# RWKV time mixing followed by a top-two mixture of experts

A Trainium2 kernel in raw Bass for eight cores, and a series of changes to it. Each change is traced through the code, then its result is given.

Each core handles one sequence of 2048 tokens: a main block runs time mixing in four chunks of 512 tokens, routes each token to two of 16 choices, and runs 15 experts plus a shared path. Each engine has its own instruction stream, and the `Done` counters `s_pe`, `s_dv` and `s_sc` together with the DMA semaphores order the streams. In `slots`, a placed choice gets row `ef * CAP + rk` of `xg_d`, and an unplaced one gets a spill row at or above `NS`; gpsimd scatters the normalised rows there and later gathers the expert results from `yr_d`. After the main block, a loop guarded by `nc.If(most > CAP)` serves the ranks at or above `CAP` in `PASSES - 1` passes, ordered by `nc.all_engine_barrier()` and by `landed`, which waits on a DMA semaphore, clears it and then meets a barrier.

## The inputs

The reference program's inputs, by name, type and shape, before any split over the cores:

~~~text
L0_attn_x: float32 [8, 2048, 1024]
L0_attn_time_decay: float32 [1024]
L0_attn_time_first: float32 [1024]
L0_attn_time_mix_k: float32 [1, 1, 1024]
L0_attn_time_mix_v: float32 [1, 1, 1024]
L0_attn_time_mix_r: float32 [1, 1, 1024]
L0_attn_W_key: float32 [1024, 1024]
L0_attn_W_value: float32 [1024, 1024]
L0_attn_W_receptance: float32 [1024, 1024]
L0_attn_W_output: float32 [1024, 1024]
L0_ffn_router_w: float32 [1024, 16]
L0_ffn_router_bias: float32 [16]
L0_ffn_expert_gate_w: float32 [15, 1024, 512]
L0_ffn_expert_up_w: float32 [15, 1024, 512]
L0_ffn_expert_down_w: float32 [15, 512, 1024]
L0_ffn_conv_w: float32 [512, 1024, 3]
L0_ffn_shared_up_w: float32 [1024, 512]
L0_ffn_shared_down_w: float32 [512, 1024]
~~~

## The kernel

This version passes the check below. Parts that the changes do not touch are left out, as marked.

~~~python
import numpy as np
import concourse.bass as bass
import concourse.mybir as mybir
from concourse.bass_utils import run_bass_kernel_spmd
from contextlib import ExitStack
F32 = mybir.dt.float32
BF16 = mybir.dt.bfloat16
I32 = mybir.dt.int32
U32 = mybir.dt.uint32
AF = mybir.ActivationFunctionType
OP = mybir.AluOpType
AX = mybir.AxisListType
B, T, C = 8, 2048, 1024
CC = 8
NT = T // 128
NCH = 4
NE = 15
I = 512
ICC = 4
EPS = 1e-5
CAP = 320
NS = NE * CAP
PASSES = -(-T // CAP)
TOKTILES = [(o, min(128, CAP - o)) for o in range(0, CAP, 128)]
S_LAST = NCH - 1
NZ = -(-NS // 512)
class Done:
    def __init__(self, sem, ms, px):
        self.sem, self.ms, self.px, self.v = sem, ms, px, 0
    def __call__(self, inst, key=None):
        inst.then_inc(self.sem, 1)
        self.v += 1
        if key is not None:
            self.ms[self.px + ":" + key] = self.v
def build_one(ms, rec):
    nc = bass.Bass("TRN2", target_bir_lowering=False)
    def MS(key):
        return 1 if rec else ms[key]
    def dram(name, shape, dt=F32, kind="ExternalInput"):
        return nc.dram_tensor(name, shape, dt, kind=kind)
    x_d = dram("x", [T, C])
    wk_d, wv_d, wr_d, wo_d = (dram(n, [C, C]) for n in ("wk", "wv", "wr", "wo"))
    par_d = dram("par", [128, 40])
    cst_d = dram("cst", [128, 48])
    tri_d = dram("tri", [128, 256])
    gw_d = dram("gw", [NE, C, I])
    uw_d = dram("uw", [NE, C, I])
    dw_d = dram("dw", [NE, I, C])
# ... lines 49 to 53 left out
    ln2_d = dram("ln2_d", [T, C], BF16, "Internal")
    xg_d = dram("xg_d", [NS + 2 * T, C], BF16, "Internal")
    yr_d = dram("yr_d", [NS + T, C], F32, "Internal")
    out_d = dram("out", [T, C], F32, "ExternalOutput")
    BASE = 16512
    pos = [BASE]
    def place(name, shape, dt, off=None):
        n = int(np.prod(shape[1:])) * (2 if dt == BF16 else 4)
        if off is None:
            off = pos[0]
            pos[0] += -(-n // 32) * 32
        return nc.alloc_sbuf_tensor_at(name, shape, dt, offset=off), off
# ... lines 66 to 108 left out
    ssum, _ = place("ssum", [128, 4], F32)
    okt, _ = place("okt", [128, NT, 2], F32)
    kpt, _ = place("kpt", [128, NT, 2], F32)
    slt, _ = place("slt", [128, NT, 2], F32)
    ef, _ = place("ef", [128, NT, 2], F32)
    rk, _ = place("rk", [128, NT, 2], F32)
    wraw, _ = place("wraw", [128, NT, 2], F32)
    wm, _ = place("wm", [128, NT, 2], F32)
    idx, _ = place("idx", [128, 2, NT], I32)
    sidx1, _ = place("sidx1", [128, NT], I32)
    flg, _ = place("flg", [128, 1], F32)
    flg_i, _ = place("flg_i", [128, 1], I32)
    assert pos[0] <= 212863, pos[0]
    wsl = [place(f"wsl{j}", [128, 4096], BF16, o_a + 8192 * j)[0] for j in range(6)]
    wsl += [place(f"wsl{6 + j}", [128, 4096], BF16, o_m1 + 8192 * j)[0] for j in range(3)]
    xgT = [place(f"xgT{j}", [128, CC, CAP], BF16, o_b + 5120 * j)[0] for j in range(3)]
    cwS, _ = place("cwS", [128, 24, I], BF16, o_m0)
    suS, _ = place("suS", [128, CC, I], BF16, o_lt)
# ... lines 127 to 130 left out
    ysb = [place(f"ysb{j}", [128, C], F32, o_x1 + 4096 * j)[0] for j in range(2)]
    hE = [place(f"hE{j}", [128, ICC, CAP], BF16, o_x1 + 8192 + 4096 * j)[0] for j in range(2)]
    fx = [place(f"fx{j}", [128, C], F32, o_a + 12288 * j)[0] for j in range(4)]
    fy = [[place(f"fy{j}_{c}", [128, C], F32, o_a + 12288 * j + 4096 * (c + 1))[0] for c in range(2)]
# ... lines 135 to 139 left out
    U = lambda cc: par[:, cc:cc + 1]
    TM = lambda b, cc: par[:, 16 + 8 * b + cc:17 + 8 * b + cc]
    IOTA = cst[:, 0:16]
    RB = cst[:, 16:32]
    TOK = cst[:, 32:48]
    TRI = tri[:, 0:128]
    ONES = tri[:, 128:256]
    cur = lnT[:, :, 16:528]
    prev = lnT[:, :, 15:527]
    def slot_view(m):
        if m % 3 == 2:
            return wsl[m % 9].rearrange("p (k o) -> p k o", k=ICC)
        return wsl[m % 9].rearrange("p (k o) -> p k o", k=CC)
    def w_src(m):
        return (gw_d, uw_d, dw_d)[m % 3][m // 3].rearrange("(k p) o -> p k o", p=128)
    with ExitStack() as st:
        sem = lambda n: st.enter_context(nc.semaphore(n))
        ps = st.enter_context(nc.psum_tensor("ps", [128, 8, 512], F32))
# ... lines 158 to 171 left out
        s_xgt = [sem(f"s_xgt{i}") for i in range(3)]
        s_ls = [sem(f"s_ls{i}") for i in range(2)]
        s_ys = [sem(f"s_ys{i}") for i in range(2)]
        s_fx = [sem(f"s_fx{i}") for i in range(4)]
        s_fy = [sem(f"s_fy{i}") for i in range(4)]
        s_out = [sem(f"s_out{i}") for i in range(4)]
        s_z = sem("s_z")
        s_fg, s_fs = sem("s_fg"), sem("s_fs")
        PE, DV, SC = Done(s_pe, ms, "t"), Done(s_dv, ms, "v"), Done(s_sc, ms, "s")
        blocks = [("S", 0), ("S", 1)] + [("E", e) for e in range(NE)] + [("S", 2), ("S", 3)]
        gu = {}
        for b in blocks:
            for ic in range(ICC):
                gu[(b, ic)] = len(gu)
        ftiles_after = {(("S", 3), 0): [0, 1], (("S", 3), 1): [2, 3], (("S", 3), 2): [4, 5],
                        (("S", 3), 3): list(range(6, 16))}
        def ytile(e, j):
            return e * len(TOKTILES) + j
        def slots(v, gs, first, settle):
            n = gs.stop - gs.start
            tokb = TOK[:, gs].unsqueeze(2).broadcast_to([128, n, 2])
            DV(v.tensor_scalar(okt[:, gs, :], rk[:, gs, :], CAP - 0.5, None, OP.is_lt))
            if not first:
                settle()
                DV(v.scalar_tensor_tensor(okt[:, gs, :], rk[:, gs, :], -0.5, okt[:, gs, :], OP.is_gt, OP.mult))
            DV(v.tensor_scalar(kpt[:, gs, :], ef[:, gs, :], NE - 0.5, None, OP.is_gt))
            DV(v.scalar_tensor_tensor(slt[:, gs, :], ef[:, gs, :], float(CAP), rk[:, gs, :], OP.mult, OP.add))
            settle()
            DV(v.tensor_tensor(slt[:, gs, :], slt[:, gs, :], tokb, OP.subtract))
            if first:
                DV(v.tensor_tensor(wm[:, gs, :], kpt[:, gs, :], okt[:, gs, :], OP.max))
                settle()
            DV(v.scalar_tensor_tensor(okt[:, gs, :], kpt[:, gs, :], 0.5, okt[:, gs, :], OP.is_lt, OP.mult))
            settle()
            DV(v.tensor_tensor(slt[:, gs, :], slt[:, gs, :], okt[:, gs, :], OP.mult))
            DV(v.tensor_tensor(wm[:, gs, :], wraw[:, gs, :], wm[:, gs, :] if first else okt[:, gs, :], OP.mult))
            settle()
            DV(v.tensor_tensor(idx[:, :, gs].rearrange("p c t -> p t c"), slt[:, gs, :], tokb, OP.add))
            DV(v.scalar_tensor_tensor(kpt[:, gs, 1:2], okt[:, gs, 1:2], float(-T), slt[:, gs, 1:2], OP.mult, OP.add))
            settle()
            DV(v.scalar_tensor_tensor(sidx1[:, gs].unsqueeze(2), kpt[:, gs, 1:2], float(T), tokb[:, :, 1:2],
                                      OP.add, OP.add))
        main = ExitStack()
        blk = main.enter_context(nc.Block())
        @blk.tensor
        def _(t):
            def unit(s, d):
                n = 8 * s + d
                for b, key in enumerate(("k", "v", "r")):
                    if d % 4 == 0 and s == 0:
                        t.wait_ge(s_w[b][d // 4], 16)
                    if d == 0:
                        t.wait_ge(s_dv, MS(f"v:x{key}{s}"))
                    if n >= 2:
                        if b == 0:
                            t.wait_ge(s_sc, MS(f"s:e{n - 2}"))
                        elif b == 1:
                            t.wait_ge(s_dv, MS(f"v:ev{n - 2}"))
                        else:
                            t.wait_ge(s_dv, MS(f"v:y{n - 2}"))
                    for kc in range(CC):
                        mm = t.matmul(ps[:, 2 * b + n % 2, :], wqkv[:, b, kc, 128 * d:128 * (d + 1)],
                                      mix[s % 2][:, b, kc, :], start=(kc == 0), stop=(kc == CC - 1))
                    PE(mm, f"{key}{n}")
            def wo_tile(g):
                c, i = g // 4, g % 4
                if g == 0:
                    t.wait_ge(s_wo, 16)
                if i == 0:
                    t.wait_ge(s_dv, MS(f"v:y{8 * c + 7}"))
                    if c >= 1:
                        t.wait_ge(s_dv, MS(f"v:rkf{c - 1}"))
                else:
                    t.wait_ge(s_dv, MS(f"v:x1_{g - 1}"))
                for h in range(2):
# ... lines 247 to 250 left out
            def logits(c):
                if c == 0:
                    t.wait_ge(s_rw, 16 * 3)
                t.wait_ge(s_dv, MS(f"v:x1_{4 * c + 3}"))
                for i in range(4):
                    t.wait_ge(s_l2t[i], 16 * (c + 1))
                    for kc in range(CC):
                        mm = t.matmul(ps[:, 6, 16 * i:16 * (i + 1)], ln2T[:, kc, 128 * i:128 * (i + 1)],
                                      rwS[:, kc, :], start=(kc == 0), stop=(kc == CC - 1))
                PE(mm, f"lg{c}")
            def ranks(c):
                t.wait_ge(s_dv, MS(f"v:oh{c}"))
                for i in range(4):
                    for j in range(i):
                        t.matmul(ps[:, 7, 16 * i:16 * (i + 1)], ONES, ohb[:, j, :], start=(j == 0), stop=False)
                    t.matmul(ps[:, 7, 16 * i:16 * (i + 1)], TRI, ohb[:, i, :], start=(i == 0), stop=True)
                for j in range(4):
                    mm = t.matmul(ps[:, 7, 64:80], ONES, ohb[:, j, :], start=(j == 0), stop=(j == 3))
                PE(mm, f"rk{c}")
            def gate_up(b, ic):
# ... lines 271 to 277 left out
                elif n == 2:
                    t.wait_ge(s_dv, MS("v:y31"))
                else:
                    t.wait_ge(s_dv, MS(f"v:h{n - 3}"))
                osl = slice(128 * ic, 128 * (ic + 1))
                if kind == "S":
# ... lines 284 to 299 left out
                    PE(mm, f"u{n}")
                else:
                    if ic == 0:
                        t.wait_ge(s_xgt[q % 3], 16 * (q // 3 + 1))
                    for j, (bank, key) in enumerate(((pg, "g"), (pu, "u"))):
# ... lines 305 to 307 left out
                        for kc in range(CC):
                            mm = t.matmul(ps[:, bank, 0:CAP], slot_view(m)[:, kc, osl], xgT[q % 3][:, kc, :],
                                          start=(kc == 0), stop=(kc == CC - 1))
                        PE(mm, f"{key}{n}")
            def down(e):
# ... lines 313 to 315 left out
                for j, (o, w) in enumerate(TOKTILES):
                    q = ytile(e, j)
                    for h in range(2):
                        if q == 0:
                            t.wait_ge(s_dv, MS(f"v:rkf{S_LAST}"))
                        elif h == 0:
                            t.wait_ge(s_sc, MS(f"s:y{q - 1}"))
                        else:
                            t.wait_ge(s_dv, MS(f"v:yo{q - 1}"))
                        for kc in range(ICC):
# ... lines 326 to 329 left out
            def final(g):
                c, i = g // 4, g % 4
                if g == 0:
                    t.wait_ge(s_sd, 16)
                    t.wait_ge(s_sc, MS(f"s:y{ytile(NE - 1, len(TOKTILES) - 1)}"))
                    t.wait_ge(s_dv, MS(f"v:yo{ytile(NE - 1, len(TOKTILES) - 1)}"))
                else:
                    t.wait_ge(s_dv, MS(f"v:fa{g - 1}"))
                t.wait_ge(s_dv, MS(f"v:h{gu[(('S', c), ICC - 1)]}"))
# ... lines 339 to 363 left out
            for b in blocks[1:]:
                for ic in range(ICC):
                    gate_up(b, ic)
                    if ic == 1 and late is not None:
                        down(late)
                        late = None
# ... lines 370 to 374 left out
        def _(v):
            def diff(s):
                if s >= 2:
                    v.wait_ge(s_pe, MS(f"t:r{8 * (s - 1) - 1}"))
                for i in range(4):
                    v.wait_ge(s_lt[i], 16 * (s + 1))
                DV(v.tensor_tensor(mix[s % 2][:, 2], cur, prev, OP.subtract), f"diff{s}")
            def mixadd(s, b):
                v.wait_ge(s_sc, MS(f"s:mx{s}_{b}"))
                DV(v.tensor_tensor(mix[s % 2][:, b], mix[s % 2][:, b], prev, OP.add), f"x{'kvr'[b]}{s}")
                if b == 2 and s < S_LAST:
                    v.wait_ge(s_dv, DV.v)
                    DV(v.tensor_copy(lnT[:, :, 15:16], lnT[:, :, 527:528]), f"halo{s}")
            def y(n):
                s, d = n // 8, n % 8
                if n == 8:
                    v.wait_ge(s_z, 16 * NZ)
                if d == 0 and s >= 2:
                    v.wait_ge(s_pe, MS(f"t:wo{4 * (s - 2) + 3}"))
                v.wait_ge(s_sc, MS(f"s:rec{n}"))
                v.wait_ge(s_dv, MS(f"v:num{n}"))
                DV(v.tensor_tensor(yT[s % 2][:, d, :], evb[n % 2][:], ps[:, 4 + n % 2, :], OP.mult), f"y{n}")
            def wkv(n):
                d = n % 8
                e_, ev_ = eb[n % 2], evb[n % 2]
                decay = ewt[:, d:d + 1].broadcast_to([128, 512])
                v.wait_ge(s_dv, DV.v)
                DV(v.tensor_copy(PQ[:, :, 0:1], car[:, d, :].unsqueeze(2)), f"ci{n}")
                v.wait_ge(s_sc, MS(f"s:e{n}"))
                v.wait_ge(s_pe, MS(f"t:v{n}"))
                DV(v.tensor_tensor(ev_[:], e_[:], ps[:, 2 + n % 2, :], OP.mult), f"ev{n}")
                DV(v.tensor_tensor_scan(PQ[:, 1, 1:513], decay, e_[:], car[:, d, 1:2], OP.mult, OP.add), f"Q{n}")
                if n >= 1:
                    y(n - 1)
                v.wait_ge(s_dv, MS(f"v:Q{n}"))
                DV(v.scalar_tensor_tensor(den[:], e_[:], eut[:, d:d + 1], PQ[:, 1, 0:512], OP.mult, OP.add), f"den{n}")
                v.wait_ge(s_dv, MS(f"v:ev{n}"))
                DV(v.tensor_tensor_scan(PQ[:, 0, 1:513], decay, ev_[:], car[:, d, 0:1], OP.mult, OP.add), f"P{n}")
                v.wait_ge(s_sc, MS(f"s:E{n}"))
                v.wait_ge(s_dv, MS(f"v:den{n}"))
                DV(v.scalar_tensor_tensor(ps[:, 4 + n % 2, :], ps[:, 4 + n % 2, :], 1.0, den[:], OP.add, OP.mult), f"D{n}")
                v.wait_ge(s_dv, MS(f"v:P{n}"))
                DV(v.scalar_tensor_tensor(ev_[:], ev_[:], eut[:, d:d + 1], PQ[:, 0, 0:512], OP.mult, OP.add), f"num{n}")
                DV(v.tensor_copy(car[:, d, :].unsqueeze(2), PQ[:, :, 512:513]), f"co{n}")
            def x1add(g):
                v.wait_ge(s_pe, MS(f"t:wo{g}"))
                v.wait_ge(s_x1l[g % 2], 16 * (g // 2 + 1))
                DV(v.tensor_tensor(x1r[g % 2][:], x1r[g % 2][:], ps[:, 6:8, :].rearrange("p a b -> p (a b)"), OP.add),
                   f"x1_{g}")
            def ln2norm(g):
                c, i = g // 4, g % 4
                v.wait_ge(s_sc, MS(f"s:rs2_{g}"))
                if c >= 1:
                    v.wait_ge(s_scat[i], 32 * c)
                    v.wait_ge(s_yc[i], 16 * c)
                    v.wait_ge(s_l2t[i], 16 * c)
                    v.wait_ge(s_l2s[i], 16 * c)
                DV(v.tensor_scalar(ln2tok[i][:], x1r[g % 2][:], st2[g % 2][:, 1:2], st2[g % 2][:, 4:5], OP.add, OP.mult),
                   f"ln2n{g}")
            def top2(c):
                gs = slice(4 * c, 4 * c + 4)
                v.wait_ge(s_pe, MS(f"t:lg{c}"))
                DV(v.tensor_tensor(lg[:], ps[:, 6, 0:64].rearrange("p (a b) -> p a b", a=4),
                                   RB.unsqueeze(1).broadcast_to([128, 4, 16]), OP.add), f"lgev{c}")
                v.wait_ge(s_dv, DV.v)
                for i in range(4):
# ... lines 441 to 456 left out
            def place_rows(c):
# ... lines 458 to 460 left out
                DV(v.tensor_tensor(rkf[:], ps[:, 7, 0:64].rearrange("p (a b) -> p a b", a=4),
                                   cnt[:].unsqueeze(1).broadcast_to([128, 4, 16]), OP.add))
                v.wait_ge(s_dv, DV.v)
                DV(v.tensor_tensor(cnt[:], cnt[:], ps[:, 7, 64:80], OP.add), f"rkf{c}")
                for i in range(2):
                    DV(v.tensor_tensor(ohr[:, :, i, :], oh[:, :, i, :], rkf[:], OP.mult))
                v.wait_ge(s_sc, MS(f"s:rex{c}"))
                DV(v.tensor_reduce(ssum[:], dl[:, :, 0:16], AX.X, OP.add))
                v.wait_ge(s_dv, DV.v - 1)
                DV(v.tensor_reduce(rk[:, gs, :], ohr[:], AX.X, OP.add))
                v.wait_ge(s_dv, DV.v - 1)
                DV(v.scalar_tensor_tensor(ssum[:].unsqueeze(2), ssum[:].unsqueeze(2), 1e-6, dl[:, :, 16:17], OP.mult, OP.add))
                v.wait_ge(s_dv, DV.v)
                DV(v.tensor_scalar(ssum[:], ssum[:], 1.0, None, OP.add))
                v.wait_ge(s_dv, DV.v)
                DV(v.reciprocal(wraw[:, gs, 0:1], ssum[:].unsqueeze(2)))
                v.wait_ge(s_dv, DV.v)
                DV(v.tensor_tensor(wraw[:, gs, 1:2], wraw[:, gs, 0:1], dl[:, :, 16:17], OP.mult), f"wr{c}")
                slots(v, gs, True, lambda: v.wait_ge(s_dv, DV.v))
                DV.ms[f"v:idx{c}"] = DV.v
            def hmul(b, ic):
                n = gu[(b, ic)]
# ... lines 483 to 486 left out
                if kind == "S":
                    if n == 0:
                        v.wait_ge(s_pe, MS("t:wo15"))
                    DV(v.tensor_tensor(hS[q][:, ic, :], sg[n % 2][:], ps[:, pu, :], OP.mult), f"h{n}")
                else:
                    if ic == 0 and q >= 2:
                        v.wait_ge(s_pe, MS(f"t:d{ytile(q - 2, len(TOKTILES) - 1)}_1"))
                    DV(v.tensor_tensor(hE[q % 2][:, ic, :], sg[n % 2][:, 0:CAP], ps[:, pu, 0:CAP], OP.mult), f"h{n}")
            def yout(e):
                for j, (o, w) in enumerate(TOKTILES):
                    q = ytile(e, j)
                    v.wait_ge(s_pe, MS(f"t:d{q}_1"))
                    if q >= 2:
                        v.wait_ge(s_ys[q % 2], 16 * (q // 2))
                    DV(v.tensor_copy(ysb[q % 2][0:w, 512:1024], ps[0:w, 7, :]), f"yo{q}")
            def final(g):
                f = g % 4
                v.wait_ge(s_pe, MS(f"t:f{g}"))
                v.wait_ge(s_fx[f], 16 * (g // 4 + 1))
                DV(v.tensor_tensor(fx[f][:], fx[f][:], ps[:, 6:8, :].rearrange("p a b -> p (a b)"), OP.add), f"fa{g}")
                v.wait_ge(s_fy[f], 32 * (g // 4 + 1))
                for c in range(2):
                    v.wait_ge(s_dv, DV.v)
                    DV(v.scalar_tensor_tensor(fx[f][:], fy[f][c][:], wm[:, g, c:c + 1], fx[f][:], OP.mult, OP.add), f"o{g}")
            DV(v.memset(epst[:], EPS), "eps")
            DV(v.memset(yT[1][:], 0.0), "zero")
# ... lines 513 to 560 left out
            for b in blocks[1:]:
                for ic in range(ICC):
                    hmul(b, ic)
                    if ic == 1 and late is not None:
                        yout(late)
                        late = None
# ... lines 567 to 571 left out
        def _(s_):
            def ln_stats(src, scr, junk):
                SC(s_.activation(junk, src, AF.Copy, accum_out=scr[:, 0:1]))
                s_.wait_ge(s_sc, SC.v)
                SC(s_.activation(scr[:, 1:2], scr[:, 0:1], AF.Copy, scale=-1.0 / C))
                s_.wait_ge(s_sc, SC.v)
                SC(s_.activation(junk, src, AF.Square, bias=scr[:, 1:2], accum_out=scr[:, 2:3]))
                s_.wait_ge(s_sc, SC.v)
                SC(s_.activation(scr[:, 3:4], scr[:, 2:3], AF.Ln, scale=1.0 / C, bias=epst[:]))
                s_.wait_ge(s_sc, SC.v)
                SC(s_.activation(scr[:, 4:5], scr[:, 3:4], AF.Exp, scale=-0.5))
            def ln1(g):
                s_.wait_ge(s_x[g % 2], 16 * (g // 2 + 1))
                if g >= 2:
                    s_.wait_ge(s_lt[(g - 2) % 4], 16 * ((g - 2) // 4 + 1))
                scr = st1[g % 2]
                ln_stats(xr[g % 2][:], scr, ln1tok[g % 2][:])
                s_.wait_ge(s_sc, SC.v)
                SC(s_.activation(scr[:, 5:6], scr[:, 1:2], AF.Copy, scale=scr[:, 4:5]))
                s_.wait_ge(s_sc, SC.v)
                SC(s_.activation(ln1tok[g % 2][:], xr[g % 2][:], AF.Identity, scale=scr[:, 4:5], bias=scr[:, 5:6]),
                   f"ln1n{g}")
            def ln2(g):
                s_.wait_ge(s_dv, MS(f"v:x1_{g}"))
                if g % 4 == 0:
                    gl = 4 * (g // 4 + 2) + 2
                    if gl < NT:
                        s_.wait_ge(s_lt[2], 16 * (gl // 4 + 1))
                ln_stats(x1r[g % 2][:], st2[g % 2], ln1tok[0][:])
                SC.ms[f"s:rs2_{g}"] = SC.v
            def mixes(s, k0, k1):
                s_.wait_ge(s_dv, MS(f"v:diff{s}"))
                for k in range(k0, k1):
                    b, cc = k // CC, k % CC
                    if b == 2:
                        s_.wait_ge(s_sc, SC.v - 1)
                    SC(s_.activation(mix[s % 2][:, b, cc, :], mix[s % 2][:, 2, cc, :], AF.Copy, scale=TM(b, cc)))
                    if cc == CC - 1:
                        SC.ms[f"s:mx{s}_{b}"] = SC.v
            def ex(n):
                if n >= 2:
                    s_.wait_ge(s_dv, MS(f"v:den{n - 2}"))
                s_.wait_ge(s_pe, MS(f"t:k{n}"))
                SC(s_.activation(eb[n % 2][:], ps[:, n % 2, :], AF.Exp), f"e{n}")
                s_.wait_ge(s_pe, MS(f"t:r{n}"))
                SC(s_.activation(ps[:, 4 + n % 2, :], ps[:, 4 + n % 2, :], AF.Exp, scale=-1.0), f"E{n}")
            def rec_(n):
                s_.wait_ge(s_dv, MS(f"v:D{n}"))
                SC(s_.activation(ps[:, 4 + n % 2, :], ps[:, 4 + n % 2, :], AF.Ln))
                s_.wait_ge(s_sc, SC.v)
                SC(s_.activation(ps[:, 4 + n % 2, :], ps[:, 4 + n % 2, :], AF.Exp, scale=-1.0), f"rec{n}")
            def rex(c):
                s_.wait_ge(s_dv, MS(f"v:dl{c}"))
                SC(s_.activation(dl[:, :, 0:17], dl[:, :, 0:17], AF.Exp), f"rex{c}")
            def silu(b, ic):
                n = gu[(b, ic)]
                s_.wait_ge(s_pe, MS(f"t:g{n}"))
                if n >= 2:
                    s_.wait_ge(s_dv, MS(f"v:h{n - 2}"))
                w = 512 if b[0] == "S" else CAP
                SC(s_.activation(sg[n % 2][:, 0:w], ps[:, 2 * (n % 3), 0:w], AF.Silu), f"si{n}")
            def yout(e):
                for j, (o, w) in enumerate(TOKTILES):
                    q = ytile(e, j)
                    s_.wait_ge(s_pe, MS(f"t:d{q}_0"))
                    if q >= 2:
                        s_.wait_ge(s_ys[q % 2], 16 * (q // 2))
                    SC(s_.activation(ysb[q % 2][0:w, 0:512], ps[0:w, 6, :], AF.Copy), f"y{q}")
# ... lines 640 to 667 left out
            for g in range(12, 16):
                ln2(g)
            silu(("S", 0), 0)
            silu(("S", 0), 1)
            rex(3)
            silu(("S", 0), 2)
            silu(("S", 0), 3)
            late = None
            for b in blocks[1:]:
                for ic in range(ICC):
                    silu(b, ic)
                    if ic == 1 and late is not None:
                        yout(late)
                        late = None
                if b[0] == "E":
                    late = b[1]
        @blk.gpsimd
        def _(g_):
            def scatter(c):
                for i in range(4):
                    g = 4 * c + i
                    g_.wait_ge(s_dv, MS(f"v:ln2n{g}"))
                    g_.dma_start(yr_d[NS + 128 * g:NS + 128 * (g + 1), :], ln2tok[i][:]).then_inc(s_yc[i], 16)
                g_.wait_ge(s_dv, MS(f"v:idx{c}"))
                for i in range(4):
                    g = 4 * c + i
                    for k in range(2):
                        rows = idx[:, 0, g:g + 1] if k == 0 else sidx1[:, g:g + 1]
                        g_.indirect_dma_start(xg_d[:], bass.IndirectOffsetOnAxis(ap=rows, axis=0),
                                              ln2tok[i][:], None).then_inc(s_scat[i], 16)
            def expert_w(m):
                e, j = m // 3, m % 3
                if m >= 9:
                    p = m - 9
                    if j == 2:
                        g_.wait_ge(s_pe, MS(f"t:d{ytile(p // 3, len(TOKTILES) - 1)}_1"))
                    else:
                        g_.wait_ge(s_pe, MS(f"t:{'gu'[j]}{gu[(('E', p // 3), ICC - 1)]}"))
                g_.dma_start(slot_view(m), w_src(m)).then_inc(s_ew[m % 9], 16)
            g_.dma_start(par[:], par_d[:]).then_inc(s_par, 16)
            for h in range(2):
                for b, wd in enumerate((wk_d, wv_d, wr_d)):
                    g_.dma_start(wqkv[:, b, :, 512 * h:512 * (h + 1)],
                                 wd.rearrange("(k p) d -> p k d", p=128)[:, :, 512 * h:512 * (h + 1)]
                                 ).then_inc(s_w[b][h], 16)
            g_.dma_start(wo[:], wo_d.rearrange("(k p) d -> p k d", p=128)).then_inc(s_wo, 16)
            g_.dma_start(cst[:], cst_d[:]).then_inc(s_rw, 16)
            g_.dma_start(tri[:], tri_d[:]).then_inc(s_rw, 16)
            g_.dma_start(rwS[:], rw_d.rearrange("(k p) o -> p k o", p=128)).then_inc(s_rw, 16)
            g_.wait_ge(s_dv, MS("v:zero"))
            for r0 in range(0, NS, 512):
                n = min(512, NS - r0)
                g_.dma_start(xg_d[r0:r0 + n, :].rearrange("(p a) c -> p a c", a=4),
                             yT[1][0:n // 4].rearrange("p a c -> p (a c)").rearrange("p (a c) -> p a c", a=4)
                             ).then_inc(s_z, 16)
            g_.wait_ge(s_z, 16 * NZ)
            scatter(0)
            g_.wait_ge(s_dv, MS("v:xr3"))
            g_.dma_start(suS[:], su_d.rearrange("(k p) o -> p k o", p=128)).then_inc(s_su, 16)
            g_.wait_ge(s_pe, MS("t:r23"))
            for kk in range(3):
                g_.dma_start(cwS[:, CC * kk:CC * (kk + 1), :], cw_d[kk].rearrange("(k p) o -> p k o", p=128)
                             ).then_inc(s_cw, 16)
            scatter(1)
            scatter(2)
            g_.wait_ge(s_pe, MS("t:r31"))
            for m in range(3):
                expert_w(m)
            scatter(3)
            for m in range(3, 9):
                expert_w(m)
            g_.wait_ge(s_pe, MS("t:lg3"))
            g_.dma_start(sdS[:], sd_d.rearrange("(k p) o -> p k o", p=128)).then_inc(s_sd, 16)
            for m in range(9, 3 * NE):
                expert_w(m)
            for j in range(2):
                g_.wait_ge(s_ys[j], 16 * ((NE * len(TOKTILES) + 1 - j) // 2))
            for i in range(4):
                g_.wait_ge(s_yc[i], 16 * NCH)
            for g in range(NT):
                f = g % 4
                if g >= 4:
                    g_.wait_ge(s_out[f], 16 * (g // 4))
                for k in range(2):
                    g_.indirect_dma_start(fy[f][k][:], None, yr_d[:],
                                          bass.IndirectOffsetOnAxis(ap=idx[:, k, g:g + 1], axis=0)
                                          ).then_inc(s_fy[f], 16)
        @blk.sync
        def _(sy):
            def ld_x(g):
                if g >= 2:
                    sy.wait_ge(s_sc, MS(f"s:ln1n{g - 2}"))
                sy.dma_start(xr[g % 2][:], x_d[128 * g:128 * (g + 1), :]).then_inc(s_x[g % 2], 16)
            def tr1(g):
                c, i = g // 4, g % 4
                sy.wait_ge(s_sc, MS(f"s:ln1n{g}"))
                if i == 0:
                    sy.wait_ge(s_dv, MS(f"v:halo{c - 1}" if c else "v:halo"))
                sy.dma_start_transpose(lnT[:, :, 16 + 128 * i:144 + 128 * i], ln1tok[g % 2][:]).then_inc(s_lt[i], 16)
            def ld_x1(g):
                if g >= 2:
                    sy.wait_ge(s_x1s[g % 2], 16 * (g // 2))
                    sy.wait_ge(s_dv, MS(f"v:ln2n{g - 2}"))
                sy.dma_start(x1r[g % 2][:], x_d[128 * g:128 * (g + 1), :]).then_inc(s_x1l[g % 2], 16)
            def st_x1(g):
                sy.wait_ge(s_dv, MS(f"v:x1_{g}"))
                sy.dma_start(x1_d[128 * g:128 * (g + 1), :], x1r[g % 2][:]).then_inc(s_x1s[g % 2], 16)
            def tr2(g):
                c, i = g // 4, g % 4
                sy.wait_ge(s_dv, MS(f"v:ln2n{g}"))
                if c >= 1 and i == 0:
                    sy.wait_ge(s_pe, MS(f"t:lg{c - 1}"))
                sy.dma_start_transpose(ln2T[:, :, 128 * i:128 * (i + 1)], ln2tok[i][:]).then_inc(s_l2t[i], 16)
                sy.dma_start(ln2_d[128 * g:128 * (g + 1), :], ln2tok[i][:]).then_inc(s_l2s[i], 16)
            def ld_ls(q):
                t0 = 512 * q
                for i in range(4):
                    sy.wait_ge(s_l2s[i], 16 * (q + 1))
                if q >= 2:
                    sy.wait_ge(s_pe, MS(f"t:u{gu[(('S', q - 2), ICC - 1)]}"))
                if q == 0:
                    sy.wait_ge(s_dv, MS("v:halo_s"))
                    sy.dma_start_transpose(lnS[0][:, :, 16:528], ln2_d[0:512, :]).then_inc(s_ls[0], 16)
                else:
                    sy.dma_start_transpose(lnS[q % 2][:, :, 0:528], ln2_d[t0 - 16:t0 + 512, :]).then_inc(s_ls[q % 2], 16)
            def ld_xg(e):
                if e >= 3:
                    sy.wait_ge(s_pe, MS(f"t:u{gu[(('E', e - 3), ICC - 1)]}"))
                sy.dma_start_transpose(xgT[e % 3][:], xg_d[CAP * e:CAP * (e + 1), :]).then_inc(s_xgt[e % 3], 16)
            def st_y(e):
                for j, (o, w) in enumerate(TOKTILES):
                    q = ytile(e, j)
                    sy.wait_ge(s_sc, MS(f"s:y{q}"))
                    sy.wait_ge(s_dv, MS(f"v:yo{q}"))
                    sy.dma_start(yr_d[CAP * e + o:CAP * e + o + w, :], ysb[q % 2][0:w, :]).then_inc(s_ys[q % 2], 16)
            def ld_fx(g):
                f = g % 4
                if g >= 4:
                    sy.wait_ge(s_out[f], 16 * (g // 4))
                sy.dma_start(fx[f][:], x1_d[128 * g:128 * (g + 1), :]).then_inc(s_fx[f], 16)
# ... lines 808 to 857 left out
            sy.wait_ge(s_pe, MS("t:wo15"))
            for e in range(3):
                ld_xg(e)
            for e in range(NE):
                st_y(e)
                if e + 3 < NE:
                    ld_xg(e + 3)
                if e == 6:
                    ld_ls(2)
                    ld_ls(3)
                if e == NE - 2:
                    sy.wait_ge(s_pe, MS(f"t:d{ytile(NE - 3, len(TOKTILES) - 1)}_1"))
                    ld_fx(0)
                    ld_fx(1)
            sy.wait_ge(s_pe, MS(f"t:d{ytile(NE - 2, len(TOKTILES) - 1)}_1"))
            ld_fx(2)
            ld_fx(3)
            for g in range(NT):
                sy.wait_ge(s_dv, MS(f"v:o{g}"))
                sy.dma_start(out_d[128 * g:128 * (g + 1), :], fx[g % 4][:]).then_inc(s_out[g % 4], 16)
                if g + 4 < NT:
                    ld_fx(g + 4)
            for f in range(4):
                sy.wait_ge(s_out[f], 16 * 4)
        main.close()
        def landed(eng, s_dma, n):
            eng.wait_ge(s_dma, 16 * n)
            if s_dma is s_fg:
                eng.dma_reset(range(s_dma.num, s_dma.num + 1))
            eng.sem_clear(s_dma)
            nc.all_engine_barrier()
        everyone = slice(0, NT)
        most = nc.values_load(flg_i[0:1, 0:1])
        with nc.If(most > CAP):
            with nc.Fori(0, PASSES - 1):
                nc.all_engine_barrier()
                nc.vector.tensor_scalar(rk[:], rk[:], float(-CAP), None, OP.add)
                nc.all_engine_barrier()
                slots(nc.vector, everyone, False, nc.all_engine_barrier)
                nc.all_engine_barrier()
                for g in range(NT):
                    nc.gpsimd.dma_start(fbl[:], ln2_d[128 * g:128 * (g + 1), :]).then_inc(s_fg, 16)
                    landed(nc.gpsimd, s_fg, 1)
                    for k in range(2):
                        rows = idx[:, 0, g:g + 1] if k == 0 else sidx1[:, g:g + 1]
                        nc.gpsimd.indirect_dma_start(
                            xg_d[:], bass.IndirectOffsetOnAxis(ap=rows, axis=0),
                            fbl[:], None).then_inc(s_fg, 16)
                        landed(nc.gpsimd, s_fg, 1)
                for e in range(NE):
                    for j in range(3):
                        nc.gpsimd.dma_start(slot_view(j), w_src(3 * e + j)).then_inc(s_fg, 16)
                    nc.sync.dma_start_transpose(xgT[0][:], xg_d[CAP * e:CAP * (e + 1), :]).then_inc(s_fs, 16)
                    landed(nc.sync, s_fs, 1)
                    landed(nc.gpsimd, s_fg, 3)
                    for ic in range(ICC):
                        for j in range(2):
                            for kc in range(CC):
                                nc.tensor.matmul(ps[:, 4 * j + ic, 0:CAP],
                                                 slot_view(j)[:, kc, 128 * ic:128 * (ic + 1)], xgT[0][:, kc, :],
                                                 start=(kc == 0), stop=(kc == CC - 1))
                    nc.all_engine_barrier()
                    nc.scalar.activation(fbs[:, :, 0:CAP], ps[:, 0:4, 0:CAP], AF.Silu)
                    nc.all_engine_barrier()
                    nc.vector.tensor_tensor(hE[0][:], fbs[:, :, 0:CAP], ps[:, 4:8, 0:CAP], OP.mult)
                    nc.all_engine_barrier()
                    for j, (o, w) in enumerate(TOKTILES):
                        for h in range(2):
                            for kc in range(ICC):
                                nc.tensor.matmul(ps[0:w, 2 * j + h, :], hE[0][:, kc, o:o + w],
                                                 slot_view(2)[:, kc, 512 * h:512 * (h + 1)],
                                                 start=(kc == 0), stop=(kc == ICC - 1))
                    nc.all_engine_barrier()
                    for j, (o, w) in enumerate(TOKTILES):
                        nc.vector.tensor_copy(fby[j][0:w, :], ps[0:w, 2 * j:2 * j + 2, :].rearrange("p a b -> p (a b)"))
                    nc.all_engine_barrier()
                    for j, (o, w) in enumerate(TOKTILES):
                        nc.sync.dma_start(yr_d[CAP * e + o:CAP * e + o + w, :], fby[j][0:w, :]).then_inc(s_fs, 16)
                    landed(nc.sync, s_fs, len(TOKTILES))
                for g in range(NT):
                    rows = slice(128 * g, 128 * (g + 1))
                    nc.gpsimd.dma_start(fbx[0][:], out_d[rows, :]).then_inc(s_fg, 16)
                    for k in range(2):
                        nc.gpsimd.indirect_dma_start(
                            fbx[1 + k][:], None, yr_d[:],
                            bass.IndirectOffsetOnAxis(ap=idx[:, k, g:g + 1], axis=0)).then_inc(s_fg, 16)
                    landed(nc.gpsimd, s_fg, 3)
                    for k in range(2):
                        nc.vector.scalar_tensor_tensor(fbx[0][:], fbx[1 + k][:], wm[:, g, k:k + 1], fbx[0][:],
                                                       OP.mult, OP.add)
                        nc.all_engine_barrier()
                    nc.sync.dma_start(out_d[rows, :], fbx[0][:]).then_inc(s_fs, 16)
                    landed(nc.sync, s_fs, 1)
        nc.end_ifs()
    return nc
def build():
    ms = {}
    build_one(ms, True)
    return build_one(ms, False)
def make_in_maps(inputs):
    f32 = lambda k: np.asarray(inputs[k], np.float32)
    col = lambda a: a.reshape(CC, 128).T
    par = np.concatenate([col(f32("L0_attn_" + n)) for n in
                          ("time_first", "time_decay", "time_mix_k", "time_mix_v", "time_mix_r")], axis=1)
    iota = np.broadcast_to(np.arange(16, dtype=np.float32), (128, 16))
    rb = np.broadcast_to(f32("L0_ffn_router_bias").reshape(1, 16), (128, 16))
    tok = (NS + 128 * np.arange(16, dtype=np.float32)[None, :] + np.arange(128, dtype=np.float32)[:, None])
    tri = np.triu(np.ones((128, 128), np.float32), 1)
    cc = np.ascontiguousarray
    shared = {
        "wk": cc(f32("L0_attn_W_key").T),
        "wv": cc(f32("L0_attn_W_value").T),
        "wr": cc(f32("L0_attn_W_receptance").T),
        "wo": cc(f32("L0_attn_W_output").T),
        "par": cc(par),
        "cst": cc(np.concatenate([iota, rb, tok], axis=1).astype(np.float32)),
        "tri": cc(np.concatenate([tri, np.ones((128, 128), np.float32)], axis=1)),
        "gw": cc(f32("L0_ffn_expert_gate_w")),
        "uw": cc(f32("L0_ffn_expert_up_w")),
        "dw": cc(f32("L0_ffn_expert_down_w")),
        "cw": cc(f32("L0_ffn_conv_w").transpose(2, 1, 0)),
# ... lines 979 to 984 left out
def kernel(**inputs):
    nc = build()
    in_maps = make_in_maps(inputs)
    res = run_bass_kernel_spmd(nc, in_maps, core_ids=list(range(B)))
    return np.ascontiguousarray(
        np.stack([res.results[b]["out"] for b in range(B)], axis=0)).astype(np.float32)
~~~

## The check

Each version is built for the chip and then run in the instruction-level simulator with its race detector on. The run must end, and the outputs must be finite and agree with the reference within bounds. A version can fail by a data race (a PSUM bank conflict among them), a semaphore race, a deadlock, NaN or inf, wrong values, a read of memory that it has not written, or a refusal by the build. The simulator fills memory that was never written with NaN and refuses most reads of bytes that still belong to an earlier tile.

## Change 1, to the kernel above

This one passes the check and is taken as given; some later changes start from it.

~~~diff
--- before.py
+++ after.py
@@ -692,8 +692,7 @@
                 for i in range(4):
                     g = 4 * c + i
                     for k in range(2):
-                        rows = idx[:, 0, g:g + 1] if k == 0 else sidx1[:, g:g + 1]
-                        g_.indirect_dma_start(xg_d[:], bass.IndirectOffsetOnAxis(ap=rows, axis=0),
+                        g_.indirect_dma_start(xg_d[:], bass.IndirectOffsetOnAxis(ap=idx[:, k, g:g + 1], axis=0),
                                               ln2tok[i][:], None).then_inc(s_scat[i], 16)
             def expert_w(m):
                 e, j = m // 3, m % 3
@@ -948,7 +947,6 @@
                         nc.all_engine_barrier()
                     nc.sync.dma_start(out_d[rows, :], fbx[0][:]).then_inc(s_fs, 16)
                     landed(nc.sync, s_fs, 1)
-        nc.end_ifs()
     return nc
 def build():
     ms = {}
~~~

## Change 2, on top of change 1

~~~diff
--- before.py
+++ after.py
@@ -18,7 +18,7 @@
 I = 512
 ICC = 4
 EPS = 1e-5
-CAP = 320
+CAP = 128
 NS = NE * CAP
 PASSES = -(-T // CAP)
 TOKTILES = [(o, min(128, CAP - o)) for o in range(0, CAP, 128)]
@@ -692,7 +692,8 @@
                 for i in range(4):
                     g = 4 * c + i
                     for k in range(2):
-                        g_.indirect_dma_start(xg_d[:], bass.IndirectOffsetOnAxis(ap=idx[:, k, g:g + 1], axis=0),
+                        rows = idx[:, 0, g:g + 1] if k == 0 else sidx1[:, g:g + 1]
+                        g_.indirect_dma_start(xg_d[:], bass.IndirectOffsetOnAxis(ap=rows, axis=0),
                                               ln2tok[i][:], None).then_inc(s_scat[i], 16)
             def expert_w(m):
                 e, j = m // 3, m % 3
@@ -898,9 +899,8 @@
                     nc.gpsimd.dma_start(fbl[:], ln2_d[128 * g:128 * (g + 1), :]).then_inc(s_fg, 16)
                     landed(nc.gpsimd, s_fg, 1)
                     for k in range(2):
-                        rows = idx[:, 0, g:g + 1] if k == 0 else sidx1[:, g:g + 1]
                         nc.gpsimd.indirect_dma_start(
-                            xg_d[:], bass.IndirectOffsetOnAxis(ap=rows, axis=0),
+                            xg_d[:], bass.IndirectOffsetOnAxis(ap=idx[:, k, g:g + 1], axis=0),
                             fbl[:], None).then_inc(s_fg, 16)
                         landed(nc.gpsimd, s_fg, 1)
                 for e in range(NE):
~~~

The change lowers `CAP` from 320 to 128, returns `scatter` to `sidx1` for second choices, and makes the fallback loop's scatters use `idx` for both choices. Two things are to be checked: whether fallback scatters that name the same `xg_d` row are ordered by `landed`, and whether the waits on `s_ys` and the reuse of `ysb` hold with one entry in `TOKTILES`.

The fallback loop issues one scatter per `k`, and `landed(nc.gpsimd, s_fg, 1)` follows each. For an unplaced choice `okt` is 0, so `idx` equals `tokb`, row `NS + t`, for both `k`. With 15 * 128 = 1920 slots for 2048 tokens, some tokens do name that row twice. `landed` waits for 16, and the Trainium skill's page "DMA: Bandwidth & Descriptors" says that the full 16 means all data landed, so the second write starts after the first has ended. In the main block `scatter` has no such wait, but `sidx1` sends an unplaced second choice to `NS + T + t`. Those rows run from 3968 to 6015, inside the 6016 rows of `xg_d` and apart from 1920 to 3967.

`TOKTILES` is now `[(0, 128)]`, so `ytile(e, 0)` is `e` and there are 15 stores. Even numbers make eight and odd ones seven; `(NE * len(TOKTILES) + 1 - j) // 2` gives 16 // 2 = 8 and 15 // 2 = 7. A writer of `ysb[q % 2]` waits for `q // 2` earlier stores of its parity, which are exactly the stores of `q - 2` and before.

Verdict: it passes the check.

Result: the version passed the check.

## Change 3, on top of change 2

~~~diff
--- before.py
+++ after.py
@@ -899,8 +899,9 @@
                     nc.gpsimd.dma_start(fbl[:], ln2_d[128 * g:128 * (g + 1), :]).then_inc(s_fg, 16)
                     landed(nc.gpsimd, s_fg, 1)
                     for k in range(2):
+                        rows = idx[:, 0, g:g + 1] if k == 0 else sidx1[:, g:g + 1]
                         nc.gpsimd.indirect_dma_start(
-                            xg_d[:], bass.IndirectOffsetOnAxis(ap=idx[:, k, g:g + 1], axis=0),
+                            xg_d[:], bass.IndirectOffsetOnAxis(ap=rows, axis=0),
                             fbl[:], None).then_inc(s_fg, 16)
                         landed(nc.gpsimd, s_fg, 1)
                 for e in range(NE):
~~~

The change makes the fallback loop's second scatter take its rows from `sidx1[:, g:g + 1]` instead of `idx[:, 1, g:g + 1]`. Two things are to be checked: whether `sidx1` is rewritten by `slots` in each pass and has landed before the gpsimd queue reads it, and whether every row it names lies within `xg_d` and outside the expert slots when the choice is not placed.

`slots(nc.vector, everyone, False, nc.all_engine_barrier)` stands inside `nc.Fori`, and its last instruction writes `sidx1[:, gs]` for all 16 tiles. Its input `kpt[:, gs, 1:2]` is written one instruction earlier, with `settle()`, here a barrier, between them. After the call comes another `nc.all_engine_barrier()`, then the load of `fbl` with its own `landed`. Only then does gpsimd read `sidx1[:, g:g + 1]`. The next pass rewrites it behind the barriers of all later scatters, so each pass reads its own rows.

`slt` is multiplied by `okt` before `idx` and `kpt[:, gs, 1:2]` are made from it. When `okt` is 1, `rk` lies between 0 and 127 and `ef` is at most 14. Then `sidx1` is `ef * CAP + rk - tok - T + T + tok`, a slot of at most 14 * 128 + 127 = 1919. When `okt` is 0, it is `T + tok`, with `tok` from 1920 to 3967: rows 3968 to 6015. `xg_d` has `NS + 2 * T` = 6016 rows, and `ld_xg` and the fallback transposes read only rows below 1920. All values stay below 2^24, so the fp32 arithmetic is exact.

Verdict: it passes the check.

Result: the version passed the check.

## Change 4, on top of change 1

~~~diff
--- before.py
+++ after.py
@@ -18,7 +18,7 @@
 I = 512
 ICC = 4
 EPS = 1e-5
-CAP = 320
+CAP = 128
 NS = NE * CAP
 PASSES = -(-T // CAP)
 TOKTILES = [(o, min(128, CAP - o)) for o in range(0, CAP, 128)]
~~~

The change lowers `CAP` from 320 to 128 while `scatter` and the fallback loop keep their present row indices. Two things are to be checked: whether the two scatters that `scatter` issues for one `g` name disjoint rows of `xg_d` or are ordered, and whether the `PASSES - 1` fallback passes serve every choice whose `rk` is at or above `CAP`.

`scatter` issues two indirect DMAs per `g`, with rows `idx[:, 0, g:g + 1]` and `idx[:, 1, g:g + 1]`. In `slots` an unplaced choice has `okt` 0, so `slt` becomes 0 and `idx` becomes `tokb`: row `NS + t`, whichever choice it is. `CAP` of 128 leaves 15 * 128 = 1920 slots for 2048 tokens, so at least 128 tokens have neither choice placed. Both their scatters write one row of `xg_d`.

Between the two DMAs the gpsimd stream has no wait. Each raises `s_scat[i]` by 16, and the wait on it that precedes them, `32 * c` in `ln2norm`, covers only earlier chunks. The Trainium skill's page "DMA: Bandwidth & Descriptors" says that two DMAs through the same engine are not ordered, so the two writes race. Both carry the same bytes of `ln2tok[i]` to a spill row that no expert load reads, so a chip would keep correct values; the race rule is still broken.

`PASSES` is 16, and 15 passes shift `rk` by 128 each, which covers ranks 128 to 2047. That loop comes after the main block's race.

Verdict: it fails with a data race.

Result: the version failed with a data race.

~~~text
RaceCondition: Single-core race (core 0)
WRITE(xg_d) without proper synchronization with prior op WRITE(xg_d) that updates s_scat3 to 48, but this WRITE only waited on s_scat3 >= 32. Both are SDMA packets (numbered per (queue, engine) ring, over the whole run, in the order their producers registered them): prior is packet #41 on SWDGE queue 0 (qPoolDynamic) engine 0; current is packet #42 on SWDGE queue 0 (qPoolDynamic) engine 0: same ring (engine 0), but no packet from #41 up to (not including) #42 carries DMB or WB, and a bit on the later packet itself orders nothing before it. Remedy: DMB or WB on the earlier packet (or one betwee [cut]
[cut]
~~~

## Change 5, on top of change 2

~~~diff
--- before.py
+++ after.py
@@ -882,8 +882,6 @@
         main.close()
         def landed(eng, s_dma, n):
             eng.wait_ge(s_dma, 16 * n)
-            if s_dma is s_fg:
-                eng.dma_reset(range(s_dma.num, s_dma.num + 1))
             eng.sem_clear(s_dma)
             nc.all_engine_barrier()
         everyone = slice(0, NT)
@@ -899,8 +897,9 @@
                     nc.gpsimd.dma_start(fbl[:], ln2_d[128 * g:128 * (g + 1), :]).then_inc(s_fg, 16)
                     landed(nc.gpsimd, s_fg, 1)
                     for k in range(2):
+                        rows = idx[:, 0, g:g + 1] if k == 0 else sidx1[:, g:g + 1]
                         nc.gpsimd.indirect_dma_start(
-                            xg_d[:], bass.IndirectOffsetOnAxis(ap=idx[:, k, g:g + 1], axis=0),
+                            xg_d[:], bass.IndirectOffsetOnAxis(ap=rows, axis=0),
                             fbl[:], None).then_inc(s_fg, 16)
                         landed(nc.gpsimd, s_fg, 1)
                 for e in range(NE):
~~~

The change removes the `dma_reset` call on `s_fg` from `landed` and makes the fallback loop's second scatter take its rows from `sidx1`. Two things are to be checked: whether `sidx1` holds the current pass's rows when the gpsimd queue reads it, and whether `s_fg` may be cleared by `sem_clear` and used again by gpsimd DMAs without `dma_reset`.

`sidx1` is written by the last instruction of `slots`, and `nc.all_engine_barrier()` follows the call in every pass. The load of `fbl` and its `landed` come next, and the scatter after that. Gpsimd therefore reads the current pass's rows, and an unplaced second choice goes to `T + tok`, at most row 6015 of 6016. This place holds.

`landed` now does `eng.wait_ge(s_dma, 16 * n)`, `eng.sem_clear(s_dma)` and a barrier for `s_fg` too. The loop is entered: a top-two pick names the null choice at most once, so at least 2048 choices fall on 15 experts, more than their 15 * 128 = 1920 slots. The first load of `fbl` queues 16 increments on `s_fg`, and the software DGE behind the gpsimd queue keeps that count. The wait passes at 16, the clear sets the semaphore to 0, and nothing resets the count. The barrier then drains gpsimd, and that drain waits for `s_fg` to reach 16. No DMA is left to raise it, so gpsimd stays in its drain while the other engines wait for it in the barrier.

Verdict: it fails with a semaphore race.

Result: the version failed with a semaphore race.

~~~text
SemaphoreRace: Pool (I-6825) drains, which waits for semaphore $170  to reach 16, the software DGE's count for the DMAs it queued on it, but the semaphore is at 0 after being decremented or cleared by Pool (I-6816) without a dma_reset: on hardware Pool is still waiting (dma_reset the semaphore before clearing it).
~~~
